# A change to a kernel

A Trainium2 kernel in raw Bass. Each change is traced through the code before it is run; then its result is given, and at the end why.

## The inputs

The reference program's inputs, by name, type and shape:

~~~text
x: float32 [3125, 256]
src: int32 [53125]
dst: int32 [53125]
edge_attr_10: float32 [53125, 10]
edge_attr_4: float32 [53125, 4]
edge_weight: float32 [53125]
L0_gnn_w_00_0: float32 [64, 64]
L0_gnn_w_11_0: float32 [64, 64]
L0_gnn_w_01_1: float32 [64, 64]
L0_gnn_w_10_1: float32 [64, 64]
L0_gnn_fc_w1: float32 [10, 64]
L0_gnn_fc_w2: float32 [64, 1]
L1_gnn_W1: float32 [512, 512]
L1_gnn_b1: float32 [512]
L1_gnn_W2: float32 [512, 256]
L1_gnn_b2: float32 [256]
L2_gnn_W: float32 [256, 256]
L2_gnn_att_src: float32 [8, 32]
L2_gnn_att_dst: float32 [8, 32]
L2_gnn_bias: float32 [256]
L2_gnn_ln_gamma: float32 [256]
L2_gnn_ln_beta: float32 [256]
L3_gnn_epsilon: float32 [1, 1]
L3_gnn_w1: float32 [512, 256]
L3_gnn_b1: float32 [512]
L3_gnn_g1: float32 [512]
L3_gnn_beta1: float32 [512]
L3_gnn_w2: float32 [256, 512]
L3_gnn_b2: float32 [256]
L3_gnn_g2: float32 [256]
L3_gnn_beta2: float32 [256]
~~~

## The kernel

This version passes the check below. Parts that the changes do not touch are left out, as marked.

~~~python
from contextlib import ExitStack
import numpy as np
import concourse.bass as bass
import concourse.mybir as mybir
F32 = mybir.dt.float32
I32 = mybir.dt.int32
BF16 = mybir.dt.bfloat16
ALU = mybir.AluOpType
ACT = mybir.ActivationFunctionType
AX = mybir.AxisListType
DVE_ONLY = (mybir.EngineType.DVE,)
PE_ONLY = (mybir.EngineType.PE,)
SP_ONLY = (mybir.EngineType.SP,)
P = 128
N, D = 3125, 256
E = 53125
NW = -(-N // P)
LAST = N - (NW - 1) * P
U = 8
NT = 440
assert NT % U == 0 and NT * P >= E + NW * (P - 1)
ER = 125
EC = E // ER
MUL = 64
HID = 512
# ... lines 26 to 30 left out
REC = 7
SRC, DST, EWT, COEF = 0, 1, 2, 3
A0 = 5 * P
ACCW = A0 + 4
# ... lines 35 to 39 left out
def wait_at_least(eng, sem, value):
    if not isinstance(value, int) or value > 0:
        eng.wait_ge(sem, value)
def wait_alone(eng, sem, value, waited):
    if not isinstance(value, int) or value > 0:
        eng.wait_ge(sem, value)
        eng.sem_inc(waited, 1)
# ... lines 47 to 52 left out
def over_windows(eng, step):
    for w in range(4):
        step(w, w % 2, w // 2)
    with eng.Fori(2, NW // 2) as i:
        step(i * 2, 0, i)
        step(i * 2 + 1, 1, i)
    step(NW - 1, 0, NW // 2)
def over_windows_in_two(eng, first, then):
    def step(w, u, i):
        first(w, u, i)
        if lagged(w, 1):
            then(w - 1, 1 - u, i - 1 + u)
# ... lines 65 to 68 left out
class Chain:
    def __init__(self, eng, sem, at=0):
        self.eng, self.sem, self.at = eng, sem, at
    def link(self, ins):
        ins.then_inc(self.sem, 1)
        self.at = self.at + 1
        self.eng.wait_ge(self.sem, self.at)
def one(ap):
    return ap.rearrange("p a f -> p (a f)")
def gnn_kernel(nc, x, src, dst, attr10, attr4, ew, w00, w11, w01, w10, fc1, fc2, W1, b1, W2, b2,
               gW, att_s, att_d, gbias, ggam, gbet, eps3, w1, b31, g1, be1, w2, b32, g2, be2, out):
    with ExitStack() as ctx:
        def sb(name, shape, dt=F32):
            return ctx.enter_context(nc.sbuf_tensor(name, shape, dt))
        def sem(name):
            return ctx.enter_context(nc.semaphore(name))
        rec_d = nc.dram_tensor("rec_d", (E + P, REC), F32, kind="Internal").ap()
        tab0 = nc.dram_tensor("tab0", (N, D), F32, kind="Internal").ap()
        tab1 = nc.dram_tensor("tab1", (N, HID), F32, kind="Internal").ap()
        tab2 = nc.dram_tensor("tab2", (N, D + HEADS), F32, kind="Internal").ap()
        x_d = nc.dram_tensor("x_d", (N, D), F32, kind="Internal").ap()
        tab3 = nc.dram_tensor("tab3", (N, D), F32, kind="Internal").ap()
        xs = sb("xs", [P, NW, D])
        accf = sb("acc", [P, NW * HID + 8 * HID])
        acc0 = accf[:, 0:NW * ACCW].rearrange("p (w f) -> p w f", f=ACCW)
# ... lines 94 to 101 stand in the diff
        first = plan[0:1, 0:NT]
        win = plan[32:33, :]
        unsorted = sb("unsorted", [P, 1], I32)
        idx = sb("idx", [P, U], I32)
# ... lines 106 to 110 left out
        stage = sb("stage", [P, 2, ACCW])
# ... lines 112 to 116 left out
        st = sb("st", [P, NW, 6])
        mean = sb("mean", [P, NW])
        var = sb("var", [P, NW])
        rstd = sb("rstd", [P, NW])
        nbias = sb("nbias", [P, NW])
        tmpw = sb("tmpw", [P, NW])
        epsc = sb("epsc", [P, 1])
# ... lines 124 to 126 left out
        def sems(L, *names):
            return [sem(f"{L}_{k}") for k in names]
        def by_window(table):
            return table[0:(NW - 1) * P, :].rearrange("(w p) f -> p w f", p=P)
        def store_rows(eng, table, w, rows_ap, s):
            if isinstance(w, int) and w == NW - 1:
                eng.dma_start(table[w * P:N, :], rows_ap[0:LAST, :]).then_inc(s, 16)
            else:
                eng.dma_start(table[bass.ds(w * P, P), :], rows_ap).then_inc(s, 16)
# ... lines 136 to 170 left out
        waited = sem("waited")
        s_in = sem("a_inputs"); s_fc = sem("a_radial_weights"); s_set = sem("a_set"); s_w0 = sem("l0_weights")
        s_p = sem("a_pool"); s_blk = sem("b_block"); s_blkT = sem("b_turned"); s_cpT = sem("b_turned_kept")
        s_h = sem("b_hidden"); s_silu = sem("b_silu"); s_rad = sem("b_radial"); s_radk = sem("b_radial_kept")
        s_dve = sem("b_vector"); s_plan = sem("b_plan"); s_planp = sem("b_plan_products")
        s_recw = sem("b_record_store"); s_recr = sem("b_records_ready")
        wB = wts[:, 0:5 * D].rearrange("p (t f) -> p t f", t=5)
        w0raw = stage[:, :, :]
        with nc.Block() as block:
            @block.sync
            def _(sp):
                sp.wait_ge(s_set, 5)
                sp.dma_start(a10[:, 0:EC * RB], attr10.rearrange("(p j) c -> p (j c)", p=ER)).then_inc(s_in, 16)
# ... lines 184 to 187 left out
                sp.dma_start(nxti[0:ER - 1, :], dst[1:1 + (ER - 1) * EC].rearrange("(p j) -> p j", p=ER - 1)).then_inc(s_in, 16)
                sp.dma_start(nxti[ER - 1:ER, 0:EC - 1],
                             dst[1 + (ER - 1) * EC:E].rearrange("(p j) -> p j", p=1)).then_inc(s_in, 16)
                sp.dma_start(xs[:, 0:NW - 1, :], by_window(x)).then_inc(s_in, 16)
                sp.dma_start(xs[0:LAST, NW - 1, :], x[(NW - 1) * P:N, :]).then_inc(s_in, 16)
                sp.wait_ge(s_in, 9 * 16)
            @block.scalar
            def _(act):
                act.wait_ge(s_set, 5)
                for j in range(6):
                    act.dma_start(fw1[20 * j:20 * j + 10, j, 0:MUL], fc1).then_inc(s_fc, 16)
                    act.dma_start(fw1[20 * j + 10:20 * j + 20, j, MUL:P], fc1).then_inc(s_fc, 16)
                act.dma_start(fw2[0:MUL, 0:1], fc2).then_inc(s_fc, 16)
                act.dma_start(fw2[MUL:P, 1:2], fc2).then_inc(s_fc, 16)
                for h in range(2):
                    for k, w in enumerate((w00, w11, w01, w10)):
                        act.dma_start(w0raw[MUL * h:MUL * (h + 1), 0, MUL * k:MUL * (k + 1)], w).then_inc(s_w0, 16)
# ... lines 205 to 207 left out
            def _(dve):
                dve.memset(a10[:, EC * RB:], 0.0).then_inc(s_set, 1)
                dve.memset(fw1, 0.0).then_inc(s_set, 1)
                dve.memset(fw2, 0.0).then_inc(s_set, 1)
                dve.memset(xs[:, NW - 1, :], 0.0).then_inc(s_set, 1)
                dve.memset(nxti, N).then_inc(s_set, 1)
# ... lines 214 to 224 left out
                dve.memset(cnt[:, NW:NW + 1], float(EC)).then_inc(s_dve, 1)
# ... lines 226 to 231 left out
                dve.tensor_scalar(i128, tile_f, 128.0, None, ALU.mult)
            @block.gpsimd
            def _(pool):
                pool.iota(iota_i[:, :], [[1, P]], base=0, channel_multiplier=0).then_inc(s_p, 1)
                pool.iota(tile_i, [[1, NT]], base=0, channel_multiplier=0).then_inc(s_p, 1)
                pool.memset(ident[:, :], 0.0).then_inc(s_p, 1)
# ... lines 238 to 250 stand in the diff
            for it in range(nB, nB + 3):
                step(it, it % 2)
        with nc.Block() as block:
            @block.vector
            def _(dve):
                ch = Chain(dve, s_dve, at=2)
# ... lines 257 to 260 left out
                for w in range(1, NW):
                    ch.link(dve.tensor_scalar(junk, dstf, float(P * w), None, ALU.is_lt, ALU.add,
# ... lines 263 to 286 left out
                ch.link(dve.tensor_tensor(tile_f, ps[:, 7, 0:NT], i128, ALU.add))
                dve.tensor_scalar(first[0:1, :], tile_f[0:1, :], float(E), None, ALU.min).then_inc(s_plan, 1)
                dve.wait_ge(s_planp, 3)
                ch.link(dve.tensor_scalar(w128, ps[:, 7, 0:NT], float(P * (NW - 1)), None, ALU.min))
                dve.tensor_scalar(win[0:1, U:U + NT], w128[32:33, :], 1.0 / P, None, ALU.mult).then_inc(s_plan, 1)
                def step(it, par):
# ... lines 293 to 297 left out
                        dve.tensor_copy(blkT[:, par, :].rearrange("p (b e) -> p b e", e=P)[:, :, 0:ER],
                                        ps[0:RS * RB, 0, :].rearrange("p (b e) -> p b e", e=P)[:, :, 0:ER]).then_inc(s_cpT, 1)
                    if has(it, 3):
                        k = it - 3
# ... lines 302 to 312 stand in the diff
                nc.tensor.matmul(ps[:, 7, 64:64 + NW + 2], ones[0:ER, :], cnt, start=True, stop=True).then_inc(s_planp, 1)
                pe.wait_ge(s_plan, 2)
                nc.tensor.matmul(ps[:, 7, 0:NT], dlb[0:NW, :], Mt[0:NW, :], start=True, stop=True).then_inc(s_planp, 1)
                pe.wait_ge(s_plan, 3)
                nc.tensor.matmul(ps[:, 7, 0:NT], c128[0:NW, :], Mt[0:NW, :], start=True, stop=True).then_inc(s_planp, 1)
# ... lines 318 to 344 left out
                over_blocks(pe, step)
            @block.scalar
            def _(act):
                def step(it, par):
                    if not has(it, 0):
                        return
                    wait_at_least(act, s_rad, it - 1)
# ... lines 352 to 365 stand in the diff
        total = accf[0:ER, o:o + N]; o += N
        start = accf[0:ER, o:o + N]; o += N
        before_ = accf[0:ER, o:o + EC]; o += EC
        found = accf[0:ER, o:o + EC]; o += EC
        rank = accf[0:ER, o:o + EC].bitcast(I32); o += EC
        assert o <= NW * HID + 8 * HID
        ringf = ring[:, :, :].rearrange("p u f -> p (u f)")
        dest_i, picked = ringf[0:ER, 0:N].bitcast(I32), ringf[0:ER, 0:N]
        earlier = ohk[0:ER, 0, 0, 0:ER]
        row1, rank1 = co[0:ER, 0:2, :].rearrange("p a c -> p (a c)")[:, 0:REC], idx[0:ER, 0:1]
# ... lines 376 to 381 stand in the diff
        with nc.Block() as block:
            @block.vector
            def _(dve):
                with dve.If(is_unsorted(mybir.EngineType.DVE) > 0):
                    ch = Chain(dve, s_uch)
# ... lines 387 to 389 left out
                    with dve.Fori(0, EC) as j:
                        ch = Chain(dve, s_uch, at=j * 2 + 2)
                        ch.link(dve.scalar_tensor_tensor(picked, dest, dstf[:, bass.ds(j, 1)], hist, ALU.is_equal, ALU.mult,
# ... lines 393 to 400 left out
                    ch = Chain(dve, s_uch, at=EC * 2 + 2)
                    ch.link(dve.tensor_tensor(start, start, total, ALU.subtract))
                    ch.link(dve.memset(hist, 0.0))
                    ch.link(dve.tensor_tensor_scan(picked, total, hist, 0.0, ALU.add, ALU.add))
                    ch.link(dve.tensor_tensor(start, start, picked, ALU.add))
                    with dve.Fori(0, EC) as j:
                        ch = Chain(dve, s_uch, at=j + (EC * 2 + 6))
# ... lines 408 to 413 stand in the diff
                    pe.wait_ge(s_uh, 1)
                    pe.wait_ge(s_uset, 3)
                    for n, by in enumerate((ones[0:ER, 0:ER], earlier)):
                        for k, a, b in CHUNKS:
                            if n:
                                pe.wait_ge(s_ucp, k + 1)
                            nc.tensor.matmul(ps[0:ER, k, 0:b - a], by, hist[:, a:b], start=True, stop=True).then_inc(s_upe, 1)
            @block.gpsimd
            def _(pool):
                with pool.If(is_unsorted(mybir.EngineType.Pool) > 0):
                    pool.iota(dest_i, [[1, N]], base=0, channel_multiplier=0).then_inc(s_uset, 1)
# ... lines 425 to 429 left out
                    with pool.Fori(0, EC) as j:
                        pool.tensor_copy(row1, recn[:, bass.ds(j, 1), :].rearrange("p a c -> p (a c)"))
                        pool.tensor_copy(rank1, rank[:, bass.ds(j, 1)]).then_inc(s_urow, 1)
# ... lines 433 to 509 stand in the diff
        s_idx = sem("sources")
        s_dl = sem("local_destinations")
        def gather_rows(pool, table, width, s_free, pas, g0, s_rec=None):
            def step(n, u, it):
                if u == 0 and s_rec is not None:
                    pool.wait_ge(s_rec, (it + 1) * (16 * U))
                if u % 4 == 0:
                    for k in range(4):
                        wait_at_least(pool, s_g[u + k], g0 + it * 16)
                    pool.tensor_copy(idx[:, u:u + 4], rec[:, bass.ds(n, 4), SRC]).then_inc(s_idx, 1)
                    wait_alone(pool, s_idx, pas * 2 * (NT // U) + it * 2 + u // 4 + 1, waited)
                wait_alone(pool, s_free, n + 1 - U, waited)
                pool.indirect_dma_start(ring[:, u, 0:width], None, table,
                                        bass.IndirectOffsetOnAxis(idx[:, u:u + 1], 0)).then_inc(s_g[u], 16)
            over_tiles(pool, step)
            for u in range(U):
                pool.wait_ge(s_g[u], g0 + 16 * (NT // U))
# ... lines 527 to 531 left out
        def local_dst(dve, n, it, pas, s_oh, made):
            wait_at_least(dve, s_oh, made)
            dve.tensor_tensor(dl[:, :], rec[:, bass.ds(n, U), DST], w128[:, bass.ds(n, U)], ALU.subtract).then_inc(s_dl, 1)
            dve.wait_ge(s_dl, pas * (NT // U) + 1 + it)
# ... lines 536 to 540 left out
        with nc.Block() as block:
            @block.sync
            def _(sp):
                with sp.Fori(0, NT // U) as it:
                    _, v = nc.values_load_multi_w_load_instructions(
                        first[0:1, bass.ds(it * U, U)], engines=SP_ONLY, min_val=0, max_val=E,
                        skip_runtime_bounds_check_because="the plan clamps the first edge")
                    for u in range(U):
                        sp.dma_start(rec[:, bass.ds(it * U + u, 1), :].rearrange("p a f -> p (a f)"),
                                     rec_d[bass.ds(v[u], P), :]).then_inc(s_rec, 16)
                    wait_alone(sp, s_rec, (it + 1) * (16 * U), waited)
            @block.gpsimd
            def _(pool):
                gather_rows(pool, tab0, D, s_acc, pas, g0, s_rec)
            @block.scalar
            def _(act):
                def step(n, u, it):
                    if u == 0:
                        act.wait_ge(s_rec, (it + 1) * (16 * U))
                        wait_at_least(act, s_ohk, n)
                        act.activation(co[:, :, :], rec[:, bass.ds(n, U), COEF:COEF + 4], ACT.Copy).then_inc(s_co, 1)
# ... lines 562 to 569 left out
            def _(dve):
# ... lines 571 to 577 left out
                def step(n, u, it):
                    if u == 0:
# ... lines 580 to 583 left out
                        dve.tensor_copy(c0t[:, :], rec[:, bass.ds(n, U), COEF]).then_inc(s_c0, 1)
# ... lines 585 to 587 left out
                    dve.tensor_scalar(ohc[:, u % 4, 0, :], iota_n[:, :], dl[:, u:u + 1], c0t[:, u:u + 1],
                                      ALU.is_equal, ALU.mult).then_inc(s_o0, 1)
# ... lines 590 to 596 left out
            def _(pe):
                def step(n, u, it):
# ... lines 599 to 607 left out
                    for m in range(1, 4):
                        o_ = ps[:, b, D + P * (m - 1):D + P * m] if m < 3 else ps[:, b + 1, 0:P]
# ... lines 610 to 614 left out
        with nc.Block() as block:
            @block.scalar
            def _(act):
                def step(w, u, i):
                    wait_at_least(act, s_tp, w - 1)
                    act.activation(stage[:, u, 0:A0], one(acc0[:, bass.ds(w, 1), 0:A0]), ACT.Copy).then_inc(s_cp, 1)
                over_windows(act, step)
# ... lines 622 to 639 left out
            def _(dve):
# ... lines 641 to 645 left out
                def add(w, u, i):
# ... lines 647 to 650 left out
                    dve.bn_stats(one(st[:, bass.ds(w, 1), :]), xw).then_inc(s_bn, 1)
                over_windows_in_two(dve, keep, add)
                dve.wait_ge(s_deg, 1)
        W1r = wbig[:, 0:4 * HID].rearrange("p (k f) -> p k f", k=4)
        Wd = wbig[:, 4 * HID:6 * HID].rearrange("p (k f) -> p k f", k=2)
        W2r = wbig[:, 6 * HID:8 * HID].rearrange("p (k f) -> p k f", k=4)
        b1r, b2r = rows[:, 0:HID], rows[:, HID:HID + D]
        V0, V1 = (big[:, k * NW * D:(k + 1) * NW * D].bitcast(BF16).rearrange("p (w f) -> p w f", f=HID) for k in range(2))
        V2 = xs[:, :, :].rearrange("p w f -> p (w f)").bitcast(BF16).rearrange("p (w f) -> p w f", f=HID)
        vt = ring[:, 5:7, :]
        rdeg = sb("rdeg", [P, NW])
        def bcast_row(ap, n):
# ... lines 663 to 669 stand in the diff
            "v", "first_part", "rest", "second_part", "third_part", "stored")
        s_st = [s_st, sem("n1_stored_1")]
        with nc.Block() as block:
            @block.sync
            def _(sp):
                sp.dma_start(W1r, W1.rearrange("(k p) f -> p k f", p=P)).then_inc(s_w, 16)
                sp.dma_start(b1r, bcast_row(b1, HID)).then_inc(s_w, 16)
                sp.dma_start(W2r, W2.rearrange("(k p) f -> p k f", p=P)).then_inc(s_w, 16)
                sp.dma_start(by_window(x_d), xs[:, 0:NW - 1, :]).then_inc(s_xd, 16)
                sp.dma_start(x_d[(NW - 1) * P:N, :], xs[0:LAST, NW - 1, :]).then_inc(s_xd, 16)
                def step(w, u, i):
                    sp.wait_ge(s_uk, w + 1)
                    store_rows(sp, tab1, w, ring[:, u, :], s_st[u])
                over_windows(sp, step)
# ... lines 684 to 688 left out
            def _(dve):
                combine(dve, nm, D)
                dve.wait_ge(s_w, 48)
                dve.tensor_tensor(Wd, W1r[:, 0:2, :], W1r[:, 2:4, :], ALU.subtract).then_inc(s_wd, 1)
                dve.tensor_scalar(rdeg[:, :], deg[:, :], 1e-8, None, ALU.add).then_inc(s_wd, 1)
                dve.wait_ge(s_wd, 2)
                dve.reciprocal(rdeg[:, :], rdeg[:, :]).then_inc(s_wd, 1)
# ... lines 696 to 703 left out
                def rest(w, u):
                    dve.wait_ge(s_v0, w + 1)
                    dve.tensor_tensor(vt[:, u, :], vt[:, u, :], one(V0[:, bass.ds(w, 1), :]), ALU.subtract).then_inc(s_r, 1)
                def third(w, u):
                    dve.wait_ge(s_v1, w + 1)
                    dve.wait_ge(s_xd, 32)
                    dve.tensor_tensor(one(V2[:, bass.ds(w, 1), :]), vt[:, u, :], one(V1[:, bass.ds(w, 1), :]),
                                      ALU.subtract).then_inc(s_v2, 1)
                def step(w, u, i):
                    turned_rows(w, u, i)
                    parts(w, u)
# ... lines 715 to 727 left out
            def _(act):
                norm_root(act, nm)
                def keep(w, u, i):
                    act.wait_ge(s_mm, w + 1)
                    wait_at_least(act, s_st[u], i * 16)
                    act.activation(ring[:, u, :], ps[:, 2 + u, :], ACT.Copy).then_inc(s_uk, 1)
                def first_part(w, u):
                    act.wait_ge(s_vk, w + 1)
                    act.activation(one(V0[:, bass.ds(w, 1), :]), vt[:, u, :], ACT.Copy).then_inc(s_v0, 1)
                def second_part(w, u):
                    act.wait_ge(s_r, w + 1)
                    act.activation(one(V1[:, bass.ds(w, 1), :]), vt[:, u, :], ACT.Copy).then_inc(s_v1, 1)
                def step(w, u, i):
                    wait_at_least(act, s_t, w - 1)
                    act.activation(stage[:, u, 0:D], one(xs[:, bass.ds(w, 1), :]), ACT.Relu,
                                   bias=nbias[:, bass.ds(w, 1)], scale=rstd[:, bass.ds(w, 1)]).then_inc(s_h, 1)
                    parts(w, u, i)
# ... lines 745 to 754 left out
            def _(pool):
                accumulate_clear(pool, s_clr, HID, 1)
# ... lines 757 to 782 left out
        with nc.Block() as block:
            @block.gpsimd
            def _(pool):
                gather_rows(pool, tab1, HID, s_za, pas, g0)
            @block.scalar
            def _(act):
                def relu(m, u):
                    act.wait_ge(s_za, m + 1)
                    z = hidden_rows[u % 4]
                    act.activation(z, z, ACT.Relu).then_inc(s_z, 1)
                def step(n, u, it):
                    act.wait_ge(s_t, n + 1)
                    wait_at_least(act, s_x, n - 1)
                    act.activation(oht1[:, u % 2, :], ps[:, u % 2, 0:P], ACT.Copy).then_inc(s_tk, 1)
                    if lagged(n, 1):
                        relu(n - 1, (u - 1) % U)
# ... lines 799 to 801 left out
            def _(dve):
                state = {}
                def hidden(m, u, it):
# ... lines 805 to 807 left out
                    dve.tensor_tensor(hidden_rows[u % 4], ps[:, 2 + u % 2, :], ring[:, u, :], ALU.add).then_inc(s_za, 1)
# ... lines 809 to 855 left out
        with nc.Block() as block:
            @block.sync
            def _(sp):
                sp.dma_start(b2r, bcast_row(b2, D)).then_inc(s_w, 16)
                sp.dma_start(xs[:, 0:4, :], x_d[0:4 * P, :].rearrange("(w p) f -> p w f", p=P)).then_inc(s_xd, 16)
                sp.wait_ge(s_xd, 48)
                sp.dma_start(xs[:, 4:NW - 1, :], x_d[4 * P:(NW - 1) * P, :].rearrange("(w p) f -> p w f", p=P)).then_inc(s_xd, 16)
                sp.dma_start(xs[0:LAST, NW - 1, :], x_d[(NW - 1) * P:N, :]).then_inc(s_xd, 16)
                sp.wait_ge(s_w, 64)
                sp.wait_ge(s_xd, 80)
            @block.scalar
            def _(act):
                def step(w, u, i):
                    wait_at_least(act, s_tp, w - 1)
                    act.activation(stage[:, u, 0:HID], one(acc[:, bass.ds(w, 1), 0:HID]), ACT.Copy).then_inc(s_cp, 1)
                over_windows(act, step)
# ... lines 872 to 888 left out
            def _(dve):
                dve.wait_ge(s_w, 64)
                def keep(w, u, i):
                    dve.wait_ge(s_tp, w + 1)
                    wait_at_least(dve, s_mm, w - 1)
                    dve.tensor_copy(turned[:, u, 0:HID], ps[:, u, :]).then_inc(s_tk, 1)
                def add(w, u, i):
                    dve.wait_ge(s_mm, w + 1)
                    dve.scalar_tensor_tensor(ring[:, 0, 0:D], b2r, deg[:, bass.ds(w, 1)], ps[:, 4 + u, 0:D],
                                             ALU.mult, ALU.add).then_inc(s_t1, 1)
# ... lines 899 to 904 left out
                    dve.scalar_tensor_tensor(xw, ring[:, 0, 0:D], rdeg[:, bass.ds(w, 1)], xw,
                                             ALU.mult, ALU.add).then_inc(s_x, 1)
                    dve.wait_ge(s_x, w + 1)
                    dve.bn_stats(one(st[:, bass.ds(w, 1), :]), xw).then_inc(s_bn, 1)
# ... lines 909 to 912 left out
        h2 = big[:, 0:NW * GA].rearrange("p (w f) -> p w f", f=GA)
        fin = sb("fin", [P, NW, HEADS])
        sm = sb("sm", [P, NW, HEADS])
        nm = 2
        s_wa, s_ch_2, s_h, s_t, s_tk, s_mm, s_vk = sems(
            "n2", "scores_weights", "chain", "rows", "turned", "turned_kept", "products",
            "rows_kept")
        with nc.Block() as block:
            @block.sync
            def _(sp):
                sp.dma_start(gWa[:, :, 0:D], gW.rearrange("(k p) f -> p k f", p=P)).then_inc(s_w, 16)
                sp.dma_start(attr_[:, 0, :], bcast_row(att_s.rearrange("h c -> (h c)"), D)).then_inc(s_w, 16)
                sp.dma_start(attr_[:, 1, :], bcast_row(att_d.rearrange("h c -> (h c)"), D)).then_inc(s_w, 16)
                def step(w, u, i):
# ... lines 927 to 933 stand in the diff
                dve.wait_ge(s_w, 112)
                ch = Chain(dve, s_ch_2)
                for k in range(2):
                    for s in range(2):
                        ch.link(dve.tensor_tensor(turned[:, 0, 0:D], gWa[:, k, 0:D], attr_[:, s, :], ALU.mult))
# ... lines 939 to 945 left out
                def keep(w, u, i):
                    dve.wait_ge(s_mm, w + 1)
                    dve.tensor_copy(one(h2[:, bass.ds(w, 1), :]), ps[:, 2 + u, 0:GA]).then_inc(s_vk, 1)
# ... lines 949 to 951 left out
            def _(act):
                norm_root(act, nm)
                def step(w, u, i):
                    wait_at_least(act, s_t, w - 1)
                    act.activation(stage[:, u, 0:D], one(xs[:, bass.ds(w, 1), :]), ACT.Relu,
                                   bias=nbias[:, bass.ds(w, 1)], scale=rstd[:, bass.ds(w, 1)]).then_inc(s_h, 1)
                over_windows(act, step)
            @block.gpsimd
            def _(pool):
                accumulate_clear(pool, s_clr, D + HEADS, 2)
# ... lines 962 to 1017 left out
        s_g2 = [sem(f"e2_gathered_{k}") for k in range(B3)]
# ... lines 1019 to 1035 left out
        with nc.Block() as block:
            @block.gpsimd
            def _(pool):
                def step(g, b, cnt):
# ... lines 1040 to 1043 left out
                    pool.tensor_copy(idx2[:, b, :], rec[:, bass.ds(g * U, U), SRC]).then_inc(s_idx2, 1)
# ... lines 1045 to 1052 left out
            def _(act):
                act.wait_ge(s_set, 2)
                def step(g, b, cnt):
# ... lines 1056 to 1066 left out
                    if has_a(g):
# ... lines 1068 to 1079 left out
                        act.activation(oh2[b].rearrange("p u n -> p (u n)"), oh2[b].rearrange("p u n -> p (u n)"), ACT.Relu,
                                       bias=ones[:, 0:1], scale=-1.0).then_inc(s_oh, 1)
# ... lines 1082 to 1277 left out
                def step(g, b, cnt):
                    for u in range(U):
                        if lagged(g, 2):
                            product((g - 2) * U, (b - 2) % B3, u)
                        chunk(g, b, u)
# ... lines 1283 to 1293 left out
        with nc.Block() as block:
            @block.sync
            def _(sp):
                for row, src_ in ((gb, gbias), (gg, ggam), (gB, gbet)):
                    sp.dma_start(row, bcast_row(src_, D)).then_inc(s_w, 16)
                sp.wait_ge(s_w, 160)
            @block.scalar
            def _(act):
                act.wait_ge(s_s, 1)
                act.activation(sm[:, :, :], sm[:, :, :], ACT.Exp).then_inc(s_p, 1)
                norm_root(act, 3)
                with act.Fori(0, NW) as w:
                    ow = one(o2[:, bass.ds(w, 1), :])
                    act.activation(ow, ow, ACT.Identity, bias=nbias[:, bass.ds(w, 1)],
                                   scale=rstd[:, bass.ds(w, 1)]).then_inc(s_n, 1)
            @block.vector
            def _(dve):
# ... lines 1311 to 1313 left out
                dve.tensor_tensor(sm[:, :, :], sm[:, :, :], fin[:, :, :], ALU.subtract).then_inc(s_s, 1)
# ... lines 1315 to 1324 left out
                for a, b in WINDOW_RUNS:
                    dve.wait_ge(s_n, b)
                    o_, x_ = o2[:, a:b, :], xs[:, a:b, :]
# ... lines 1328 to 1330 left out
                    for w in range(a, b):
                        dve.bn_stats(st[:, w, :], xs[:, w, :]).then_inc(s_bn, 1)
        w1T = wbig[:, 0:2 * HID].rearrange("p (k f) -> p k f", k=2)
        w2T = wbig[:, 2 * HID:4 * HID].rearrange("p (k f) -> p k f", k=4)
        w1n = wbig[:, 4 * HID:6 * HID].rearrange("p (r f) -> p r f", r=4)
        w2n = wbig[:, 6 * HID:8 * HID].rearrange("p (r f) -> p r f", r=2)
        epsn = sb("epsn", [P, 1])
        nm = 4
        s_t, s_tk, s_h = sems("n3", "turned", "turned_kept", "rows")
        with nc.Block() as block:
            @block.sync
            def _(sp):
                sp.dma_start(w1n, w1.rearrange("(r p) f -> p r f", p=P)).then_inc(s_w, 16)
                sp.dma_start(w2n, w2.rearrange("(r p) f -> p r f", p=P)).then_inc(s_w, 16)
                sp.dma_start(epsn[:, :], eps3.to_broadcast([P, 1])).then_inc(s_w, 16)
                for a, b in ((0, 8), (8, 16), (16, NW - 1)):
                    sp.wait_ge(s_h, b)
# ... lines 1348 to 1354 stand in the diff
                for g in range(2):
                    dve.wait_ge(s_t, 2 * g + 1)
                    dve.tensor_copy(w1T[:, g, :], ps[:, 2 * g, :]).then_inc(s_tk, 1)
                    dve.wait_ge(s_t, 2 * g + 2)
                    dve.tensor_copy(w2T[:, 2 * g:2 * g + 2, :].rearrange("p k f -> p (k f)"), ps[:, 2 * g + 1, :]).then_inc(s_tk, 1)
                dve.wait_ge(s_tk, 4)
# ... lines 1361 to 1374 left out
            def _(act):
                norm_root(act, nm)
                with act.Fori(0, NW) as w:
                    act.activation(one(hn[:, bass.ds(w, 1), :]), one(xs[:, bass.ds(w, 1), :]), ACT.Relu,
                                   bias=nbias[:, bass.ds(w, 1)], scale=rstd[:, bass.ds(w, 1)]).then_inc(s_h, 1)
            @block.gpsimd
            def _(pool):
                accumulate_clear(pool, s_clr, D, 3)
# ... lines 1383 to 1386 left out
        with nc.Block() as block:
            @block.gpsimd
            def _(pool):
                gather_rows(pool, tab3, D, s_acc, pas, g0)
            @block.vector
            def _(dve):
# ... lines 1393 to 1398 left out
                def step(n, u, it):
# ... lines 1400 to 1405 left out
                    dve.tensor_scalar(oh[:, u, :], iota_n[:, :], dl[:, u:u + 1], co[:, u, 0:1],
                                      ALU.is_equal, ALU.mult).then_inc(s_oh, 1)
# ... lines 1408 to 1414 left out
            def _(pe):
                def step(n, u, it):
                    pe.wait_ge(s_oh, n + 1)
                    pe.wait_ge(s_g[u], g0 + 16 + it * 16)
                    wait_at_least(pe, s_acc, n - 1)
                    nc.tensor.matmul(ps[:, u % 2, 0:D], oh[:, u, :], ring[:, u, 0:D], start=True, stop=True).then_inc(s_q, 1)
                over_tiles(pe, step)
# ... lines 1422 to 1424 left out
        with nc.Block() as block:
            @block.sync
            def _(sp):
                for row, src_ in ((r0, b31), (r1, g1), (r2, be1)):
                    sp.dma_start(row, bcast_row(src_, HID)).then_inc(s_w, 16)
                sp.wait_ge(s_w, 256)
            @block.vector
            def _(dve):
                def biased(w, u):
# ... lines 1434 to 1437 left out
                    dve.bn_stats(st[:, bass.ds(w, 1), :].rearrange("p a f -> p (a f)"), yw).then_inc(s_bn, 1)
                def step(w, u, i):
                    wait_at_least(dve, s_t, w - 1)
                    dve.scalar_tensor_tensor(stage[:, u, 0:D], one(hn[:, bass.ds(w, 1), :]), epsn[:, 0:1],
                                             one(acc[:, bass.ds(w, 1), 0:D]), ALU.mult, ALU.add).then_inc(s_g0, 1)
                    if lagged(w, 2):
                        biased(w - 2, u)
# ... lines 1445 to 1450 left out
            def _(act):
                def step(w, u, i):
                    act.wait_ge(s_t, w + 1)
                    wait_at_least(act, s_mm, w - 1)
                    act.activation(turned[:, u, 0:D], ps[:, u, 0:D], ACT.Copy).then_inc(s_tk, 1)
                over_windows(act, step)
                norm_root(act, 5)
# ... lines 1458 to 1477 left out
        with nc.Block() as block:
            @block.sync
            def _(sp):
                for row, src_ in ((c0, b32), (c1, g2), (c2, be2)):
                    sp.dma_start(row, bcast_row(src_, D)).then_inc(s_w, 16)
                sp.wait_ge(s_w, 304)
            @block.scalar
            def _(act):
                def norm(w, u):
                    wait_at_least(act, s_t, w - 1)
                    act.activation(stage[:, u, 0:HID], one(y1[:, bass.ds(w, 1), :]), ACT.Identity,
                                   bias=nbias[:, bass.ds(w, 1)], scale=rstd[:, bass.ds(w, 1)]).then_inc(s_n, 1)
# ... lines 1490 to 1496 left out
                def step(w, u, i):
                    norm(w, u)
                    if lagged(w, 1):
                        relu(w - 1, 1 - u)
                    if lagged(w, 2):
                        keep(w - 2, u)
# ... lines 1503 to 1515 left out
                def step(w, u, i):
                    s_ = stage[:, u, 0:HID]
                    dve.wait_ge(s_n, w + 1)
                    dve.tensor_tensor(s_, s_, r1, ALU.mult).then_inc(s_ga, 1)
                    dve.wait_ge(s_ga, w + 1)
                    dve.tensor_tensor(s_, s_, r2, ALU.add).then_inc(s_be, 1)
                    if lagged(w, 3):
                        biased(w - 3, 1 - u)
# ... lines 1524 to 1544 left out
                def step(w, u, i):
                    turn(w, u)
                    if lagged(w, 1):
                        products(w - 1, 1 - u)
# ... lines 1549 to 1551 left out
        with nc.Block() as block:
            @block.scalar
            def _(act):
                with act.Fori(0, NW) as w:
                    yw = one(y2[:, bass.ds(w, 1), :])
                    act.activation(yw, yw, ACT.Identity, bias=nbias[:, bass.ds(w, 1)],
                                   scale=rstd[:, bass.ds(w, 1)]).then_inc(s_n, 1)
            @block.vector
            def _(dve):
                ch = Chain(dve, s_och)
                for a, b in WINDOW_RUNS:
                    dve.wait_ge(s_n, b)
                    y_, x_ = y2[:, a:b, :], xs[:, a:b, :]
                    ch.link(dve.tensor_tensor(y_, y_, over_w(c1, n=b - a), ALU.mult))
                    ch.link(dve.tensor_tensor(y_, y_, over_w(c2, n=b - a), ALU.add))
                    dve.scalar_tensor_tensor(x_, y_, 0.0, x_, ALU.max, ALU.add).then_inc(s_o, 1)
            @block.sync
            def _(sp):
                for k, (a, b) in enumerate(WINDOW_RUNS):
                    sp.wait_ge(s_o, k + 1)
                    b = min(b, NW - 1)
                    sp.dma_start(by_window(out)[:, a:b, :], xs[:, a:b, :]).then_inc(s_out, 16)
                sp.dma_start(out[(NW - 1) * P:N, :], xs[0:LAST, NW - 1, :]).then_inc(s_out, 16)
                sp.wait_ge(s_out, 16 * (len(WINDOW_RUNS) + 1))
# ... lines 1576 to 1594 left out
~~~

## The check

Each version is built for the chip and then run in the instruction-level simulator with its race detector on. The run must end, and the outputs must be finite and agree with the reference within bounds. A version can fail by a data race, a semaphore race, a deadlock, NaN or inf, wrong values, a read of memory that it has not written, or a refusal by the build. The simulator fills memory that was never written with NaN and refuses most reads of bytes that still belong to an earlier tile.

## Change 1, to the kernel above

~~~diff
--- before.py
+++ after.py
@@ -94,8 +94,10 @@
         acc = accf[:, 0:NW * HID].rearrange("p (w f) -> p w f", f=HID)
         wbig = accf[:, NW * HID:]
         big = sb("big", [P, NW * HID])
-        ring = sb("ring", [P, U, HID])
-        rec = sb("rec", [P, NT, REC])
+        edges = sb("edges", [P, U * HID + NT * REC])
+        ring = edges[:, 0:U * HID].rearrange("p (u f) -> p u f", u=U)
+        rec = edges[:, U * HID:].rearrange("p (n c) -> p n c", c=REC)
+        h0 = edges[:, 0:NW * D].rearrange("p (w f) -> p w f", f=D)
         wp = sb("wp", [P, NT + 1])
         w128 = wp[:, 1:]
         plan = sb("plan", [P, NT + 2 * U], I32)
@@ -238,13 +240,45 @@
                 pool.wait_ge(s_p, 3)
                 pool.affine_select(out=ident[:, :], in_=ident[:, :], compare_op=ALU.not_equal, fill=1.0,
                                    base=0, pattern=[[-1, P]], channel_multiplier=1).then_inc(s_p, 1)
+        s_bn, s_var, s_sd, s_ready, s_nch = (sem("norm_" + k) for k in ("stats", "variance", "deviation", "ready", "chain"))
+        def combine(dve, k, width):
+            ch = Chain(dve, s_nch, at=9 * k)
+            dve.wait_ge(s_bn, NW * (k + 1))
+            me, mo, qe, qo = (st[:, :, i] for i in (1, 4, 2, 5))
+            ch.link(dve.tensor_tensor(mean[:, :], me, mo, ALU.add))
+            ch.link(dve.tensor_tensor(tmpw[:, :], me, mo, ALU.subtract))
+            ch.link(dve.tensor_scalar(mean[:, :], mean[:, :], 0.5, None, ALU.mult))
+            ch.link(dve.tensor_scalar(tmpw[:, :], tmpw[:, :], 0.5, None, ALU.mult))
+            ch.link(dve.tensor_tensor(tmpw[:, :], tmpw[:, :], tmpw[:, :], ALU.mult))
+            ch.link(dve.tensor_tensor(var[:, :], qe, qo, ALU.add))
+            ch.link(dve.tensor_scalar(var[:, :], var[:, :], 1.0 / width, None, ALU.mult))
+            dve.tensor_tensor(var[:, :], var[:, :], tmpw[:, :], ALU.add).then_inc(s_var, 1)
+            dve.wait_ge(s_sd, k + 1)
+            ch.link(dve.reciprocal(rstd[:, :], var[:, :]))
+            ch.link(dve.tensor_tensor(nbias[:, :], mean[:, :], rstd[:, :], ALU.mult))
+            dve.tensor_scalar(nbias[:, :], nbias[:, :], -1.0, None, ALU.mult).then_inc(s_ready, 1)
+        def norm_stats(dve, k, view):
+            with dve.Fori(0, NW) as w:
+                dve.bn_stats(one(st[:, bass.ds(w, 1), :]), one(view[:, bass.ds(w, 1), :])).then_inc(s_bn, 1)
+            combine(dve, k, D)
+        def norm_root(act, k):
+            act.wait_ge(s_var, k + 1)
+            act.activation(var[:, :], var[:, :], ACT.Sqrt, bias=epsc[:, 0:1]).then_inc(s_sd, 1)
+            act.wait_ge(s_ready, k + 1)
+        hn = big[:, 0:NW * D].rearrange("p (w f) -> p w f", f=D)
+        s_clr = sem("cleared")
+        s_tab = sem("table_stored")
+        s_h0 = sem("l0_rows")
+        s_wl = sem("l0_weights_laid")
         nB = EG // EB
-        assert nB % 2 == 1
+        assert nB % 2 == 1 and (nB - 3) * 4 == NW - 1
         def has(it, lag):
             return not isinstance(it, int) or 0 <= it - lag < nB
-        def over_blocks(eng, step):
+        def over_blocks(eng, step, after={}):
             for it in range(3):
                 step(it, it % 2)
+                if it in after:
+                    after[it]()
             with eng.Fori(1, nB // 2) as i:
                 step(i * 2 + 1, 1)
                 step(i * 2 + 2, 0)
@@ -302,11 +336,31 @@
                         dve.wait_ge(s_rad, k + 1)
                         dve.tensor_scalar(rad[:, bass.ds(k * (EB * RS), EB * RS)], ps[0:ER, 7, 0:EB * RS],
                                           C_RAD, None, ALU.mult).then_inc(s_radk, 1)
-                over_blocks(dve, step)
+                def stats(a, b):
+                    with dve.Fori(a, b) as w:
+                        dve.bn_stats(one(st[:, bass.ds(w, 1), :]), one(xs[:, bass.ds(w, 1), :])).then_inc(s_bn, 1)
+                def second_half():
+                    stats(NW // 2, NW)
+                    combine(dve, 0, D)
+                over_blocks(dve, step, {1: lambda: stats(0, NW // 2), 2: second_half})
                 dve.wait_ge(s_radk, nB)
                 dve.tensor_tensor(recn[:, :, COEF:COEF + 4], a4.rearrange("p (j c) -> p j c", c=4),
                                   rad[:, 0:EC].rearrange("p (j o) -> p j o", o=1).to_broadcast([ER, EC, 4]),
                                   ALU.mult).then_inc(s_recr, 1)
+                def put(t, half, m, k, scale):
+                    o_ = wB[MUL * half:MUL * (half + 1), t, :]
+                    o_ = o_[:, 0:MUL] if m is None else o_[:, MUL:].rearrange("p (o m) -> p o m", m=3)[:, :, m]
+                    return dve.tensor_scalar(o_, w0raw[MUL * half:MUL * (half + 1), 0, MUL * k:MUL * (k + 1)],
+                                             scale, None, ALU.mult)
+                put(0, 0, None, 0, 1.0)
+                put(0, 1, 0, 3, 1.0)
+                put(1, 0, 1, 3, 1.0)
+                put(1, 1, 2, 3, 1.0)
+                for m in range(3):
+                    put(2 + m, 0, m, 2, 1.0)
+                    last = put(2 + m, 1, None, 1, float(np.float32(1.0 / np.sqrt(3.0))))
+                last.then_inc(s_wl, 1)
+                dve.wait_ge(s_wl, 1)
             @block.tensor
             def _(pe):
                 pe.wait_ge(s_plan, 1)
@@ -352,14 +406,32 @@
                     for q in range(6):
                         act.wait_ge(s_h, it * 6 + q + 1)
                         act.activation(hid[:, par, 512 * q:512 * (q + 1)], ps[:, 1 + q, :], ACT.Silu, scale=float(1.0 / np.sqrt(10.0))).then_inc(s_silu, 1)
-                over_blocks(act, step)
+                    if not isinstance(it, int):
+                        for j in range(4):
+                            rows0((it - 3) * 4 + j)
+                def rows0(w):
+                    i = one(xs[:, bass.ds(w, 1), :])
+                    o_ = one(h0[:, bass.ds(w, 1), :])
+                    sc, bi = rstd[:, bass.ds(w, 1)], nbias[:, bass.ds(w, 1)]
+                    act.activation(o_[:, 0:MUL], i[:, 0:MUL], ACT.Relu, bias=bi, scale=sc)
+                    act.activation(o_[:, MUL:].rearrange("p (m o) -> p o m", m=3),
+                                   i[:, MUL:].rearrange("p (o m) -> p o m", m=3),
+                                   ACT.Relu, bias=bi, scale=sc).then_inc(s_h0, 1)
+                over_blocks(act, step, {1: lambda: norm_root(act, 0)})
+                rows0(NW - 1)
             @block.sync
             def _(sp):
+                for a, b in ((0, 16), (16, NW - 1)):
+                    sp.wait_ge(s_h0, b)
+                    sp.dma_start(by_window(tab0)[:, a:b, :], h0[:, a:b, :]).then_inc(s_tab, 16)
+                sp.wait_ge(s_h0, NW)
+                sp.dma_start(tab0[(NW - 1) * P:N, :], h0[0:LAST, NW - 1, :]).then_inc(s_tab, 16)
                 sp.wait_ge(s_recr, 1)
                 sp.dma_start(rec_d[0:E, :].rearrange("(p j) c -> p (j c)", p=ER),
                              recn.rearrange("p j c -> p (j c)")).then_inc(s_recw, 16)
                 sp.dma_start(rec_d[E:E + P, :], padr).then_inc(s_recw, 16)
                 sp.wait_ge(s_recw, 32)
+                sp.wait_ge(s_tab, 48)
         o = EC
         dest = accf[0:ER, o:o + N]; o += N
         hist = accf[0:ER, o:o + N]; o += N
@@ -376,6 +448,8 @@
         CHUNKS = [(k, k * 512, min(N, (k + 1) * 512)) for k in range(-(-N // 512))]
         s_uset, s_uch, s_uh, s_upe, s_ucp, s_urow, s_usc = sems(
             "u", "set", "chain", "counted", "sums", "sums_kept", "row", "scattered")
+        CLEARED = 10000
+        assert 3 * N + EC <= CLEARED
         def is_unsorted(engine):
             return nc.values_load(unsorted[0:1, 0:1], engines=(engine,), min_val=0, max_val=E,
                                   skip_runtime_bounds_check_because="it counts edges")
@@ -408,6 +482,8 @@
                         ch.link(dve.scalar_tensor_tensor(picked, dest, dstf[:, bass.ds(j, 1)], start, ALU.is_equal, ALU.mult,
                                                          accum_out=found[:, bass.ds(j, 1)]))
                     dve.tensor_tensor(rank, found, before_, ALU.add).then_inc(s_uh, 1)
+                dve.memset(accf[:, 0:CLEARED], 0.0).then_inc(s_clr, 1)
+                dve.wait_ge(s_clr, 1)
             @block.tensor
             def _(pe):
                 with pe.If(is_unsorted(mybir.EngineType.PE) > 0):
@@ -433,77 +509,8 @@
                         wait_alone(pool, s_urow, j + 1, waited)
                         pool.indirect_dma_start(rec_d, bass.IndirectOffsetOnAxis(rank1, 0), row1, None).then_inc(s_usc, 16)
                         wait_alone(pool, s_usc, j * 16 + 16, waited)
-        s_bn, s_var, s_sd, s_ready, s_nch = (sem("norm_" + k) for k in ("stats", "variance", "deviation", "ready", "chain"))
-        def combine(dve, k, width):
-            ch = Chain(dve, s_nch, at=9 * k)
-            dve.wait_ge(s_bn, NW * (k + 1))
-            me, mo, qe, qo = (st[:, :, i] for i in (1, 4, 2, 5))
-            ch.link(dve.tensor_tensor(mean[:, :], me, mo, ALU.add))
-            ch.link(dve.tensor_tensor(tmpw[:, :], me, mo, ALU.subtract))
-            ch.link(dve.tensor_scalar(mean[:, :], mean[:, :], 0.5, None, ALU.mult))
-            ch.link(dve.tensor_scalar(tmpw[:, :], tmpw[:, :], 0.5, None, ALU.mult))
-            ch.link(dve.tensor_tensor(tmpw[:, :], tmpw[:, :], tmpw[:, :], ALU.mult))
-            ch.link(dve.tensor_tensor(var[:, :], qe, qo, ALU.add))
-            ch.link(dve.tensor_scalar(var[:, :], var[:, :], 1.0 / width, None, ALU.mult))
-            dve.tensor_tensor(var[:, :], var[:, :], tmpw[:, :], ALU.add).then_inc(s_var, 1)
-            dve.wait_ge(s_sd, k + 1)
-            ch.link(dve.reciprocal(rstd[:, :], var[:, :]))
-            ch.link(dve.tensor_tensor(nbias[:, :], mean[:, :], rstd[:, :], ALU.mult))
-            dve.tensor_scalar(nbias[:, :], nbias[:, :], -1.0, None, ALU.mult).then_inc(s_ready, 1)
-        def norm_stats(dve, k, view):
-            with dve.Fori(0, NW) as w:
-                dve.bn_stats(one(st[:, bass.ds(w, 1), :]), one(view[:, bass.ds(w, 1), :])).then_inc(s_bn, 1)
-            combine(dve, k, D)
-        def norm_root(act, k):
-            act.wait_ge(s_var, k + 1)
-            act.activation(var[:, :], var[:, :], ACT.Sqrt, bias=epsc[:, 0:1]).then_inc(s_sd, 1)
-            act.wait_ge(s_ready, k + 1)
-        hn = big[:, 0:NW * D].rearrange("p (w f) -> p w f", f=D)
-        nm = 0
-        s_clr = sem("cleared")
-        s_tab = sem("table_stored")
-        s_h0 = sem("l0_rows")
-        s_wl = sem("l0_weights_laid")
-        with nc.Block() as block:
-            @block.vector
-            def _(dve):
-                norm_stats(dve, nm, xs)
-                def put(t, half, m, k, scale):
-                    o_ = wB[MUL * half:MUL * (half + 1), t, :]
-                    o_ = o_[:, 0:MUL] if m is None else o_[:, MUL:].rearrange("p (o m) -> p o m", m=3)[:, :, m]
-                    return dve.tensor_scalar(o_, w0raw[MUL * half:MUL * (half + 1), 0, MUL * k:MUL * (k + 1)],
-                                             scale, None, ALU.mult)
-                put(0, 0, None, 0, 1.0)
-                put(0, 1, 0, 3, 1.0)
-                put(1, 0, 1, 3, 1.0)
-                put(1, 1, 2, 3, 1.0)
-                for m in range(3):
-                    put(2 + m, 0, m, 2, 1.0)
-                    last = put(2 + m, 1, None, 1, float(np.float32(1.0 / np.sqrt(3.0))))
-                last.then_inc(s_wl, 1)
-                dve.wait_ge(s_wl, 1)
-            @block.scalar
-            def _(act):
-                norm_root(act, nm)
-                def step(w, u, i):
-                    i = one(xs[:, bass.ds(w, 1), :])
-                    o_ = one(hn[:, bass.ds(w, 1), :])
-                    sc, bi = rstd[:, bass.ds(w, 1)], nbias[:, bass.ds(w, 1)]
-                    act.activation(o_[:, 0:MUL], i[:, 0:MUL], ACT.Relu, bias=bi, scale=sc)
-                    act.activation(o_[:, MUL:].rearrange("p (m o) -> p o m", m=3),
-                                   i[:, MUL:].rearrange("p (o m) -> p o m", m=3),
-                                   ACT.Relu, bias=bi, scale=sc).then_inc(s_h0, 1)
-                over_windows(act, step)
-            @block.gpsimd
-            def _(pool):
-                pool.memset(accf[:, 0:NW * ACCW], 0.0).then_inc(s_clr, 1)
+                pool.memset(accf[:, CLEARED:NW * ACCW], 0.0).then_inc(s_clr, 1)
                 pool.wait_ge(s_clr, 1)
-            @block.sync
-            def _(sp):
-                sp.wait_ge(s_h0, NW)
-                sp.dma_start(by_window(tab0), hn[:, 0:NW - 1, :]).then_inc(s_tab, 16)
-                sp.dma_start(tab0[(NW - 1) * P:N, :], hn[0:LAST, NW - 1, :]).then_inc(s_tab, 16)
-                sp.wait_ge(s_tab, 32)
         s_g = [sem(f"gathered_{u}") for u in range(U)]
         s_w = sem("weights")
         s_xd = sem("x_parked")
@@ -663,7 +670,7 @@
             return ap.rearrange("(o f) -> o f", o=1).to_broadcast([P, n])
         def accumulate_clear(pool, s, width, layer):
             pool.memset(acc[:, :, 0:width], 0.0).then_inc(s, 1)
-            pool.wait_ge(s, layer + 1)
+            pool.wait_ge(s, layer + 2)
         nm = 1
         s_wd, s_h, s_t, s_tk, s_mm, s_uk, s_vk, s_v0, s_r, s_v1, s_v2, s_st = sems(
             "n1", "difference", "rows", "turned", "turned_kept", "products", "u_kept",
@@ -927,7 +934,7 @@
                     sp.wait_ge(s_vk, w + 1)
                     store_rows(sp, tab2, w, one(h2[:, bass.ds(w, 1), 0:D + HEADS]), s_tab)
                 over_windows(sp, step)
-                sp.wait_ge(s_tab, 32 + 16 * NW)
+                sp.wait_ge(s_tab, 48 + 16 * NW)
             @block.vector
             def _(dve):
                 combine(dve, nm, D)
@@ -1348,7 +1355,7 @@
                     sp.dma_start(by_window(tab3)[:, a:b, :], hn[:, a:b, :]).then_inc(s_tab, 16)
                 sp.wait_ge(s_h, NW)
                 sp.dma_start(tab3[(NW - 1) * P:N, :], hn[0:LAST, NW - 1, :]).then_inc(s_tab, 16)
-                sp.wait_ge(s_tab, 96 + 16 * NW)
+                sp.wait_ge(s_tab, 112 + 16 * NW)
             @block.vector
             def _(dve):
                 combine(dve, nm, D)
~~~

### Trace

1. Hunks in order.
- Buffers: `ring` and `rec` become views of one tensor `edges`; `h0` is a new view of `edges[:, 0:NW * D]`.
- Norm helpers: `combine`, `norm_root` and semaphores `s_bn` … `s_wl` move ahead of the block phase. `over_blocks` gains `after`.
- Vector, block phase: `stats`, `second_half`, and the `put` calls into `wB`.
- Scalar and sync, block phase: `norm_root`, `rows0` into `h0`, and three stores to `tab0` on `s_tab`.
- Unsorted block: the clear of `accf` is split between vector (`0:CLEARED`) and pool (`CLEARED:NW * ACCW`), both on `s_clr`.
- The old first-norm block goes away.
- Constants: `layer + 2`, `48 + 16 * NW`, `112 + 16 * NW`.

2. Shapes of the views. NW = 25, so `ring` takes 8·512 = 4096 elements, `rec` 440·7 = 3080, and `edges` 7176, the same bytes as before. `h0` covers 25·256 = 6400, all of `ring` and 2304 elements of `rec`; it is in bounds. The flat view `ring[:, :, :].rearrange("p u f -> p (u f)")` merges contiguous dims and stays legal.

3. Does anything else own those bytes while `h0` is live? The printed users of `ring` and `rec` come in later blocks. The unsorted block writes `dest_i` and `picked` over `ringf`, but sync ends the previous block with `sp.wait_ge(s_tab, 48)`, so all three stores have finished reading `h0`. Whether an operand of the block phase is a view of `ring` or `rec` lies in left-out lines. No printed line shows a conflict.

4. Loop counts. The new assert gives nB = 9. Integer trips are 0, 1, 2; the `Fori(1, 4)` yields 3…8; then 9, 10, 11. `rows0((it - 3) * 4 + j)` writes windows 0…3 at it = 3, 8…11 at it = 5, and 20…23 at it = 8. Trips 9 to 11 return at `has(it, 0)`. `rows0(NW - 1)` adds window 24. That makes 25 increments of `s_h0`, all from the scalar engine. Sync's waits of 16, 24 and 25 each select a definite prefix. The first `activation` of each pair carries no increment, but it precedes the second on a strict FIFO queue.

5. Does the norm handshake deadlock? Scalar enters `norm_root` after step 1 and waits for `s_var >= 1`. Vector produces it after step 2 plus `second_half`. By then scalar has finished blocks 0 and 1, with all twelve `s_silu` increments issued. Vector's lag-3 branch is not taken at it = 2, so that branch needs no radial result. The copies of turned blocks depend on PE lines left out; the printed waits form no cycle. Next, `combine` waits for `s_sd >= 1`, which scalar's Sqrt gives, and scalar then gets `s_ready`. The printed handshake closes.

6. Counts in `combine`. `stats(0, 12)` gives 12 increments of `s_bn` and `stats(12, 25)` gives 13, which meets `NW * (k + 1)` = 25. The chain makes seven links, then two, so nine for k = 0; the next use starts at 9. `xs` was filled under `sp.wait_ge(s_in, 9 * 16)` in the earlier block, and the rows beyond 53 of the last window were cleared by `dve.memset(xs[:, NW - 1, :], 0.0)`. The setting of `epsc` is left out.

7. `put` now runs on vector at the end of the block phase, reading `w0raw`, a view of `stage` filled in the first block, and writing `wB`. The final `put` increments `s_wl` and vector waits for 1; that semaphore has one producer. The wait for `s_w0` is in left-out lines.

8. The split clear as memory. With N = 3125 and EC = 425, `dest` starts at 425, `hist` at 3550, `total` at 6675, `start` at 9800, `before_` at 12925, `found` at 13350, `rank` at 13775. Vector clears 0…9999, among them `dest`, `hist`, `total` and 200 columns of `start`. Its own earlier uses are chain-linked; the `rank` addition reads `found` and `before_`, outside that range. PE's reads of `hist` feed the sums vector used for `start`. Pool clears 10000…16099, including `rank`. Its last copy of `rank` is followed by `wait_alone(pool, s_urow, j + 1, waited)`. Pool's wait for the finished `rank` is left out, though the copies need it. The two ranges are disjoint, and 25·644 = 16100 is fully covered.

9. The split clear as semaphore. On vector: `dve.memset(accf[:, 0:CLEARED], 0.0).then_inc(s_clr, 1)` then `dve.wait_ge(s_clr, 1)`. On pool: `pool.memset(accf[:, CLEARED:NW * ACCW], 0.0).then_inc(s_clr, 1)` then `pool.wait_ge(s_clr, 1)`. Is each wait met only by its own memset? `s_clr` starts at 0 and receives two increments from two engines. Nothing orders one memset against the other.

10. With `unsorted` zero, both `If` bodies are skipped and the memsets start together, 10000 columns on vector and 6100 on pool. Whichever finishes first raises `s_clr` to 1 and releases both waits. If pool is first, vector's wait passes while vector's own memset is still running; if vector is first, pool's wait passes early. With edges unsorted, pool may finish much later, and its wait is then already met by vector's increment. The Trainium skill's architecture page says engines run in parallel and synchronize only through semaphores, so no engine order repairs this. Neither value-1 wait identifies its own memset on any schedule, and no wait for 2 is printed in this block.

11. Does the count show that 2 was intended? `accumulate_clear` waits for `layer + 2`, so layer 1 waits for 3, after two clears plus its own. The later totals are right. The wait inside the unsorted block is the one left at 1, where the removed block had a single increment and 1 was the whole count.

12. Could this be reported as a data race first? The accumulators are touched in a later block, past the block boundary. If that boundary drains the engines, the bytes are safe and only the ambiguous wait remains; the early wait comes before any such access in either case.

13. Remaining constants. `s_tab` now gets 48 instead of 32 from layer 0, so `48 + 16 * NW` follows. The third table adds three stores, so 48 + 400 + 48 = 96 + 400 becomes 112 + 400 only if another 16 stands in left-out lines. The old total, 96 + 400, exceeded its visible 32 + 400 + 48 by the same 16, so the shift of 16 is consistent. The removed `nm = 0` is followed by `nm = 1` before any remaining use.

14. Weighing. The fault on every schedule is `s_clr`: two unordered increments from different engines, and two waits for 1 that either can meet. Unseen aliases of `ring` or `rec` could race earlier, but no printed line supports that. The forecast is a semaphore race in the unsorted block, with a pass possible only if the detector accepts those waits.

Verdict before the run: it fails with a semaphore race (chance of passing: 20 in 100).

### Result

The version failed with a semaphore race.

~~~text
SemaphoreRace: Pool (I-1239) waits for semaphore $123 cleared >= 1, which can be met by Pool (I-1233) (incremented it to 1) and also by DVE (I-1150) (incremented it to 2): on hardware the wait may pass after either.
~~~

## Trying a fix

Steps 9 to 11 found it: I-1239 is Pool's `pool.wait_ge(s_clr, 1)`, I-1233 Pool's memset (count 1 in this run), I-1150 the vector memset (count 2). Each wait must cover both clears, so both need 2; that keeps the later `layer + 2` totals.

~~~diff
--- before.py
+++ after.py
@@ -484,5 +484,5 @@
                     dve.tensor_tensor(rank, found, before_, ALU.add).then_inc(s_uh, 1)
                 dve.memset(accf[:, 0:CLEARED], 0.0).then_inc(s_clr, 1)
-                dve.wait_ge(s_clr, 1)
+                dve.wait_ge(s_clr, 2)
             @block.tensor
             def _(pe):
@@ -511,5 +511,5 @@
                         wait_alone(pool, s_usc, j * 16 + 16, waited)
                 pool.memset(accf[:, CLEARED:NW * ACCW], 0.0).then_inc(s_clr, 1)
-                pool.wait_ge(s_clr, 1)
+                pool.wait_ge(s_clr, 2)
         s_g = [sem(f"gathered_{u}") for u in range(U)]
         s_w = sem("weights")
~~~

Exactly two increments exist in this block, so a wait for 2 needs both memsets in either order. Each engine issues its memset before its wait, so the waits cannot block each other. The next increment comes in a later block, and `layer + 2` still counts 3 for layer 1. The remaining risk is a fault in a later phase that the first report hid, such as an `s_tab` total or a use of `edges` in left-out lines. Chance of passing: 85 in 100.

The patched version passed the check.

The pass confirms that two waits for 2 satisfy the check and that the later totals still hold; it was not run on a chip. The patch cures the fault: both memsets are finished before either engine goes on. It gives up passing the wait after one's own clear. "Each wait must cover both clears" holds only for a shared semaphore whose two increments nothing orders: one semaphore per engine would also do, with the later totals on `s_clr` recounted. No run tested either hunk alone.

## Why change 1 failed

For a wait for at least a count, an increment that it did not count but that could meet it as well is safe only when ordered after the wait or after the increments it counted; between these two memsets neither holds. Before the change, pool's memset alone raised `s_clr` in the removed block, so 1 was the whole count.

On a chip the early wait is real: an engine could pass its wait with its own memset still running. Whether a later access then meets uncleared bytes depends on what the block's end enforces, which is not printed; not run.

The trace in hindsight. Steps 9 to 11 decided it: two unordered increments, two waits for 1. Step 13 is false: "The third table adds three stores". The loop `((0, 8), (8, 16), (16, NW - 1))` stores three times and the `LAST` rows add a fourth, so 64. Hence 32 + 400 + 64 = 96 + 400 and now 48 + 400 + 64 = 112 + 400; "only if another 16 stands in left-out lines" is false, and so is the old total exceeding its stores by 16. The patched version keeps these constants. Steps 3, 5, 6 and 7 rested partly on left-out lines (aliases, PE copies, `epsc`, `s_w0`); the patched version keeps that code, so the check accepted them. Step 12's question about the block boundary stays open.

To carry over. When a clear is split between two engines that increment one semaphore, recount every wait on it. If nothing orders the two increments, a wait left at the old count can be met by either: let it cover both, order the increment it does not count after the wait or after the one it counts, or give each engine its own semaphore.
